# A change to a kernel

A Trainium2 kernel in raw Bass. Each change is traced through the code before it is run; then its result is given, and at the end why.

## The inputs

From the reference program:

~~~python
kernel_name = 'mk_conv_attn_hybrid_d2_conv_nhwc768_r4_fec9df'
~~~

The reference program's inputs, by name, type and shape:

~~~text
x: float32 [4, 16, 16, 192]
L0_conv_gate_w: float32 [8, 192]
L0_conv_fc1_w: float32 [8, 512, 192]
L0_conv_fc1_b: float32 [8, 512]
L0_conv_fc2_w: float32 [8, 192, 512]
L0_conv_fc2_b: float32 [8, 192]
L0_conv_w1_w: float32 [512, 192]
L0_conv_w1_b: float32 [512]
L0_conv_w3_w: float32 [512, 192]
L0_conv_w3_b: float32 [512]
L0_conv_w2_w: float32 [192, 512]
L0_conv_w2_b: float32 [192]
L1_attn_w_qkv: float32 [576, 192]
L1_attn_w_out: float32 [192, 192]
L1_attn_b_out: float32 [192]
L1_ffn_w_gate: float32 [192, 16]
L1_ffn_expert_bias: float32 [16]
L1_ffn_wg: float32 [16, 192, 384]
L1_ffn_wu: float32 [16, 192, 384]
L1_ffn_wd: float32 [16, 384, 192]
L1_ffn_swg: float32 [192, 384]
L1_ffn_swu: float32 [192, 384]
L1_ffn_swd: float32 [384, 192]
~~~

## The kernel

This version passes the check below. Parts that the changes do not touch are left out, as marked.

~~~python
from contextlib import ExitStack
import numpy as np
import concourse.bass as bass
from concourse import mybir
ALU = mybir.AluOpType
ACT = mybir.ActivationFunctionType
AXX = mybir.AxisListType.X
F32 = mybir.dt.float32
F32R = mybir.dt.float32r
I32 = mybir.dt.int32
U32 = mybir.dt.uint32
P = 128
IMAGES, TOKENS_IMG = 4, 256
T = IMAGES * TOKENS_IMG
NT = T // P
C = 192
CH = 96
NCH = C // CH
GROUP = C // 32
HEADS, D = 12, 16
HG = 32
HPC = P // HG
HC = HEADS // HPC
QKC = 2 * HC
HALF = T // 2
TOPK = 2
# ... lines 27 to 30 left out
EMPTY_ROW = 8192
C_IDENT = 0
C_GAVG = C_IDENT + P
C_TRI = C_GAVG + CH
C_IOTA = C_TRI + P
C_MASK = C_IOTA + P
C_TOK1 = C_MASK + TOKENS_IMG
C_BLK = C_TOK1 + TOPK * NT
C_SUBT = C_BLK + NB1 + 1
C_SUM = C_SUBT + NT * E1
C_LOW = C_SUM + HPC
C_ALL = C_LOW + 1
def constants():
# ... lines 44 to 55 left out
    c[:E1, C_SUBT:C_SUBT + NT * E1] = np.tile(e[:, None] < e[None, :], (1, NT))
# ... lines 57 to 61 left out
        self.l, self.E, self.NB, self.I, self.IC, self.hid = n, experts, blocks, inner, inner // P, hid
# ... lines 63 to 96 left out
        self.sum_ready = sem(f"L{n}_sum_ready")
def build(nc, d, out):
    with ExitStack() as ctx:
        def sb(name, shape, dt=F32):
            return ctx.enter_context(nc.sbuf_tensor(name, shape, dt))
        def sem(name):
            return ctx.enter_context(nc.semaphore(name))
        bank = ctx.enter_context(nc.psum_tensor("bank", [P, 8, 512], F32))
        xn_rows = [nc.dram_tensor(f"xn_rows{l}", [T, C], F32).ap() for l in range(2)]
        y_rows = [nc.dram_tensor(f"y_rows{l}", [TOPK * T, C], F32).ap() for l in range(2)]
        def by_tile(ap):
            return ap.rearrange("(j p) c -> p j c", p=P)
# ... lines 109 to 117 left out
        minus_low = const[:, C_LOW:C_LOW + 1]
        ones = sb("ones", [P, P])
        with nc.sbuf_tensor("w_first", [P, E1 * NCH * 2 * I1], F32) as w_first:
            pass
        wg_up = w_first[0:CH, :].rearrange("p (e k g i) -> p e k g i", e=E1, k=NCH, g=2)
# ... lines 123 to 150 left out
        q_parts = sb("q_parts", [P, HC, T], F32R)
        k_high = sb("k_high", [P, HC, T], F32R)
        k_low = sb("k_low", [P, HC, T], F32R)
# ... lines 154 to 157 left out
        def w_parts(k, c, m):
            o = NCH * QKC * P + k * C if c is None else (k * QKC + c) * P
            return w_high[:, o:o + m], w_low[:, o:o + m]
        w_second = sb("w_second", [P, E1 * (I1 // P) * C])
        fc2 = w_second[:, 0:E0 * (I0 // P) * C]
        per_expert = NCH * 2 * I1
        EARLY = a // per_expert
        MIDDLE = (a + 3 * HC * T) // per_expert
        fc2_b = w_second[:, E0 * (I0 // P) * C:(E0 * (I0 // P) + E0) * C]
        w2_b = w_second[:, (E0 * (I0 // P) + E0) * C:(E0 * (I0 // P) + E0 + 1) * C]
        with nc.sbuf_tensor("scratch", [P, 4096], F32) as scratch:
            pass
        with nc.sbuf_tensor("xn_high", [P, NCH, T], F32R) as xn_high:
            with nc.sbuf_tensor("xn_low", [P, NCH, T], F32R) as xn_low:
# ... lines 172 to 175 left out
        TABLES = TOPK * NT * (P + 2 * (NB1 + 1))
        sb("behind_tables", [P, 4096 - TABLES])
        def scratch_at(o, *dims):
            n = int(np.prod(dims))
            ap = scratch[:, o:o + n]
            return ap.rearrange("p (a b) -> p a b", a=dims[0]) if len(dims) == 2 else ap.rearrange(
                "p (a b c) -> p a b c", a=dims[0], b=dims[1])
# ... lines 183 to 211 left out
        SCAN_PAD = NT // 2
        scan = sb("scan", [P, 3, SCAN_PAD + NT, E1])
        before = sb("before", [P, NT + 1, E1])
# ... lines 215 to 236 left out
        def y_back_at(ap, tiles):
            return ap.rearrange("p (k j c) -> p k j c", k=TOPK, j=tiles)
        y_back = [[y_back_at(w_first[:, o:o + TOPK * NT // 2 * C], NT // 2)
                   for o in (E0 * NCH * I0, E0 * NCH * I0 + NCH * 2 * I0 + (I0 // P) * (C + T))],
                  [y_back_at(w_first[:, o:o + TOPK * NT // 4 * C], NT // 4)
                   for o in range(0, TOPK * NT * C, TOPK * NT // 4 * C)]]
        diag_w = scratch_at(0, TOPK * NT, P)
        neg_max = sb("neg_max", [P, 4, 4])
        exp_sum = sb("exp_sum", [P, 4, 4])
        exp_inv = sb("exp_inv", [P, 2, 4])
        o_inv = sb("o_inv", [P, 2, HPC])
        o_inv_wide = act_h[:, 0:2 * P].rearrange("p (a g d) -> p a g d", a=2, g=HPC)
        q_high = [act_h, hid_t]
        e1 = [scratch_at(1024 * i, 4, TOKENS_IMG) for i in range(3)]
        p2_t = [scratch_at(3072, 4, TOKENS_IMG),
                xn_t_room[:, 0, :].rearrange("p (a b) -> p a b", a=4),
                g_room[:].rearrange("p a (b c) -> p (a b) c", b=2)]
        s_const, s_gate0, s_sh0, s_fc1, s_fc2 = (sem(n) for n in (
            "const_loaded", "gate0_loaded", "shared0_loaded", "fc1_loaded", "fc2_loaded"))
        s_attw, s_gate1, s_sh1, s_w1a, s_w1b = (sem(n) for n in (
            "out_w_loaded", "gate1_loaded", "shared1_loaded", "gate_up_loaded", "down_loaded"))
        s_x = [sem(f"x_loaded_chunk{k}") for k in range(NCH)]
        s_qkvw, w_high_ready, w_low_ready, xn_low_ready = (
            sem("qkv_w_loaded"), sem("qkv_w_high_ready"), sem("qkv_w_low_ready"), sem("xn_low_ready"))
        s_w13, s_tables = sem("w13_loaded"), sem("tables_loaded")
        filled = sem("fills_done")
# ... lines 263 to 268 left out
        tp_ps = sem("norm_transposed_in_psum")
        tp_out = sem("norm_transposes_copied")
# ... lines 271 to 273 left out
        for l, (E, NB, I) in enumerate(((E0, NB0, I0), (E1, NB1, I1))):
            layers.append(Layer(l, E, NB, I, (hid0, hid1)[l], sem))
        L0, L1 = layers
        qk_ps, v_ps, v_out = sem("qk_in_psum"), sem("v_in_psum"), sem("v_copied")
        high_ready, parts_ready = sem("qk_high_part_ready"), sem("qk_parts_ready")
        sc_ps, nmax_ready, e1_ready, att_ready = (
            sem("scores_in_psum"), sem("neg_max_ready"), sem("exp_ready"), sem("att_ready"))
        att_t_ps, p2_ready, av_ps = sem("att_t_in_psum"), sem("p2_ready"), sem("av_in_psum")
        o_raw_ready, sums_ps, inv_ready, wide_ready, spread_ps = (
            sem("o_raw_ready"), sem("sums_in_psum"), sem("inverse_sums_ready"), sem("inverse_sums_repeated"),
            sem("inverse_sums_in_psum"))
        o_ready, proj_ps, x_new = sem("o_ready"), sem("proj_in_psum"), sem("x_updated")
        out_done = sem("out_stored")
        def chained(eng, s):
            n = [0]
            def step(ins):
                n[0] += 1
                ins.then_inc(s, 1)
            def join():
                eng.wait_ge(s, n[0])
            def go(ins):
                step(ins)
                join()
            return step, join, go
        N_HEADS = IMAGES * HEADS
        N_PAIRS = N_HEADS // 2
        N_CHUNKS = N_HEADS // HPC
        PAIRS_CHUNK = HPC // 2
        VALUES, SUMS, SPREAD, PROJECT = 1, 2, 3, 4
        def chunk_at(p, lag):
            c = (p - lag + 1) // PAIRS_CHUNK - 1
            return None if (p - lag + 1) % PAIRS_CHUNK or c < 0 or c >= N_CHUNKS else c
        def image_at(p):
            c = chunk_at(p, PROJECT)
            return c // HC if c is not None and c % HC == HC - 1 else None
        STEPS = range(N_PAIRS + PROJECT)
        SUMS_AT = TOKENS_IMG
        PASSES = ((0, 0), (1, 0), (0, 1))
        plan = {
            0: (["logits", (0, 0), (0, 1), "rows", (1, 0), "count", (1, 1), "rank", (2, 0), "expert", (2, 1), (3, 0),
                 (3, 1), "slots", (4, 0), (4, 1), (5, 0), (5, 1), (6, 0), (6, 1), "first rows", (7, 0), (7, 1)],
                ["top2", 0, "pads", 1, "ended", "expert", "blocks", "places", 2, "slots", 3, "weights", 4, "diag0", 5,
                 "diag1", 6, 7]),
            1: ([(2, 0), "count", (2, 1), "rank", (3, 0), "expert", (3, 1), (4, 0), (4, 1), (5, 0), "slots",
                 (5, 1), "out0", "out1", "out2", "first rows"],
                [0, "top2", 1, "pads", 2, "ended", "expert", "blocks", "places", 3, "slots", 4, 5, "weights"]),
        }
        SUM_BANKS = ((0, 3, 4, 5, 6, 7, 3, 4), (2, 3, 4, 0, 5, 6, 7, 1))
        def sum_at(L, j):
            return bank[:, SUM_BANKS[L.l][j], 0:C]
        SECOND_HALF = 3
        def bc(ap, axis, shape):
            return ap.unsqueeze(axis).to_broadcast(shape)
        block = ctx.enter_context(nc.Block())
        def bring_back(eng, L, k):
            for i in range(2):
                eng.wait_ge(L.scattered[i], 16 * ((L.NB + 1 - i) // 2))
            parts = len(y_back[L.l])
            for q in range(parts):
                eng.dma_start(y_back[L.l][q][:, k], by_tile(y_rows[L.l])
                              [:, k * NT + q * NT // parts:k * NT + (q + 1) * NT // parts]).then_inc(L.y_in[q], 16)
        @block.sync
        def _(sp):
# ... lines 337 to 351 left out
            sp.dma_start(by_tile(xn_rows[0]), xn_tok[:]).then_inc(xn_stored, 16)
            sp.dma_start(wqkv[:, 0:NCH * QKC * P], d["wqk"].rearrange("p k c m -> p (k c m)")).then_inc(s_qkvw, 16)
            sp.dma_start(wqkv[:, NCH * QKC * P:], d["wv"].rearrange("p k c -> p (k c)")).then_inc(s_qkvw, 16)
            sp.dma_start(gate_w[1][0:CH], d["gate1"]).then_inc(s_gate1, 16)
            sp.dma_start(gate_w[1][CH:CH + 1, 1, :], d["bias1"]).then_inc(s_gate1, 16)
            sp.dma_start(sh1[:], d["sh1"]).then_inc(s_sh1, 16)
            sp.dma_start(sh1d[:], d["sh1d"]).then_inc(s_sh1, 16)
            bring_back(sp, L0, 0)
            for s in L0.y_in[0:2]:
                sp.wait_ge(s, 16 * TOPK)
            sp.dma_start(wo, d["wo"]).then_inc(s_attw, 16)
            for e in range(EARLY):
                sp.dma_start(wg_up[:, e], d["gate_up"][:, e]).then_inc(s_w1a, 16)
            sp.wait_ge(x_biased, 1)
            sp.dma_start(w_second[:], d["down"]).then_inc(s_w1b, 16)
            sp.wait_ge(sc_ps, N_PAIRS)
            for e in range(EARLY, MIDDLE):
                sp.dma_start(wg_up[:, e], d["gate_up"][:, e]).then_inc(s_w1a, 16)
            sp.wait_ge(xn_tok_ready, 2 * NT)
            sp.dma_start(by_tile(xn_rows[1]), xn_tok[:]).then_inc(xn_stored, 16)
            for e in range(MIDDLE, E1):
                sp.dma_start(wg_up[:, e], d["gate_up"][:, e]).then_inc(s_w1a, 16)
            bring_back(sp, L1, 0)
            for q in range(4):
                t = slice(q * NT // 4, (q + 1) * NT // 4)
                sp.wait_ge(L1.sum_ready, (q + 1) * NT // 4)
                sp.dma_start(by_tile(out)[:, t], x_tok[:, t]).then_inc(out_done, 16)
            sp.wait_ge(out_done, 16 * 4)
        def pool_blocks(pool, L):
            pool.wait_ge(L.slots_ready, 1)
            pool.wait_ge(xn_stored, 16 * (L.l + 1))
            def gather(b):
                pool.indirect_dma_start(
                    rows[b % 2][:], None, xn_rows[L.l],
                    bass.IndirectOffsetOnAxis(slot_tok[:, b:b + 1].bitcast(U32), 0),
                    bounds_check=T - 1, oob_is_err=False).then_inc(L.rows_in[b % 2], 16)
            def scatter(b):
                pool.wait_ge(L.y_ready, b + 1)
                pool.indirect_dma_start(
                    y_rows[L.l], bass.IndirectOffsetOnAxis(slot_row[:, b:b + 1].bitcast(U32), 0), y[b % 2][:], None,
                    bounds_check=TOPK * T - 1, oob_is_err=False).then_inc(L.scattered[b % 2], 16)
            AHEAD = 4
# ... lines 394 to 403 left out
        def _(pool):
# ... lines 405 to 412 left out
            pool.wait_ge(x_tok_in, 32)
            nc.gpsimd.tensor_tensor(x_tok[:], x_tok[:], bc(w2_b, 1, [P, NT, C]), ALU.add).then_inc(x_biased, 1)
            pool_blocks(pool, L0)
            for c in range(N_CHUNKS):
# ... lines 417 to 423 left out
        def tp_bank(which, n):
            return 6 + n % 2 if which == 0 else (1, 2, 6, 7)[n] if which == 1 else (1, 2, 0, 7)[n]
        def act_norm_transposes(act, which, pairs):
            for n in pairs:
                act.wait_ge(tp_ps, which * (NT // 2) + n + 1)
                src = bank[:, tp_bank(which, n), :]
                if which == 0:
                    ins = nc.scalar.copy(xn_tok[:, 2 * n:2 * n + 2, :],
                                         src[:, 0:2 * C].rearrange("p (j c) -> p j c", c=C))
                else:
                    ins = nc.scalar.copy((xn_high if which == 1 else xn_t)[0:CH, :, 2 * n * P:(2 * n + 2) * P],
                                         src[0:CH].rearrange("p (k t) -> p k t", k=NCH))
                ins.then_inc(tp_out, 1)
        def act_std(act, which, half):
            act.wait_ge(var_ready, 2 * which + half)
            tiles = tok_rstd[:, half * NT // 2:(half + 1) * NT // 2]
            nc.scalar.sqrt(tiles, tiles).then_inc(std_ready, 1)
        def act_shared(act, L, s):
            ic = s % L.IC
            act.wait_ge(L.sh_a_ps, s + 1)
            if s >= 2:
                act.wait_ge(L.sh_h_ready, s - 1)
            if L.l == 0:
                ins = nc.scalar.activation(g_sh[s % 2][:], bank[:, 4 + s % 2, :], ACT.Gelu,
                                           bias=b13[:, 0, ic:ic + 1])
            else:
                ins = nc.scalar.activation(g_sh[s % 2][:], bank[:, 4 + s % 2, :], ACT.Silu)
            ins.then_inc(L.sh_g_ready, 1)
        def act_rows(act, L, b):
            act.wait_ge(L.rows_t_ps, b + 1)
            nc.scalar.copy(rows_t[0:CH], bank[0:CH, 0, 0:NCH * P].rearrange("p (k t) -> p k t", k=NCH)
                           ).then_inc(L.rows_t_ready, 1)
        def act_block(act, L, b):
            act.wait_ge(L.first_ps, b + 1)
            if L.l == 0:
                nc.scalar.activation(act_h[:], bank[:, 5, :], ACT.Gelu).then_inc(L.hid_ready, 1)
            else:
                if not isinstance(b, int) or b > 0:
                    act.wait_ge(L.hid_ready, b)
                nc.scalar.activation(act_g[:], bank[:, 5, 0:I1], ACT.Silu).then_inc(L.gate_act, 1)
        def act_blocks(act, L):
# ... lines 465 to 468 left out
            if L.l == 0:
                act.wait_ge(s_qkvw, 32)
                nc.scalar.copy(w_high, wqkv).then_inc(w_high_ready, 1)
            with act.Fori(0, (L.NB - 1) // 2) as i:
                for u in range(2):
# ... lines 474 to 477 left out
        def _(act):
            act.wait_ge(var_ready, 1)
            nc.scalar.sqrt(grp_rstd[:], grp_rstd[:]).then_inc(std_ready, 1)
            for s in range(2 * L0.IC):
                act_shared(act, L0, s)
                if s == 0:
                    act_norm_transposes(act, 0, range(NT // 2))
                if s == 3:
                    act.wait_ge(L0.gap_ready, 1)
                    nc.scalar.activation(gap_e[:], gap[:], ACT.Exp).then_inc(L0.gap_exp, 1)
                if s == 6:
                    act_rows(act, L0, 0)
            act_blocks(act, L0)
            bring_back(act, L0, 1)
            act_std(act, 1, 0)
            act_norm_transposes(act, 1, (0, 1))
            act_std(act, 1, 1)
            for n in range(2 * QKC):
                c, half = n % QKC, n // QKC
                if n == SECOND_HALF:
                    act_norm_transposes(act, 1, (2, 3))
                act.wait_ge(qk_ps, n + 1)
                if c < HC:
                    if n >= 2:
                        act.wait_ge(parts_ready, n - 1)
                    ins = nc.scalar.copy(q_high[n % 2][:].bitcast(F32R), bank[:, n % 6, :])
                else:
                    ins = nc.scalar.mul(k_high[:, c - HC, half * HALF:(half + 1) * HALF], bank[:, n % 6, :],
                                        D ** -0.5)
                ins.then_inc(high_ready, 1)
            def exp_scores(p):
                act.wait_ge(nmax_ready, p + 1)
                if p >= 3:
                    act.wait_ge(att_t_ps, p - 2)
                for q in range(4):
                    ins = nc.scalar.activation(e1[p % 3][:, q, :], bank[:, 2 * (p % 2) + q // 2, (q % 2) * 256:(q % 2 + 1) * 256],
                                               ACT.Exp, bias=neg_max[:, p % 4, q:q + 1],
                                               accum_out=exp_sum[:, p % 4, q:q + 1])
                ins.then_inc(e1_ready, 1)
            def exp_att(p):
                act.wait_ge(att_t_ps, p + 1)
                if p >= 3:
                    act.wait_ge(av_ps, (p - 3) // PAIRS_CHUNK + 1)
                nc.scalar.activation(p2_t[p % 3].rearrange("p a b -> p (a b)"),
                                     bank[:, 4:6, :].rearrange("p a b -> p (a b)"), ACT.Exp).then_inc(p2_ready, 1)
            def out_copy(c):
                act.wait_ge(av_ps, c + 1)
                if c >= 2:
                    act.wait_ge(o_ready, c - 1)
                nc.scalar.copy(o_raw[:, c % 2, :], bank[:, 6, 0:TOKENS_IMG]).then_inc(o_raw_ready, 1)
            act.wait_ge(v_ps, NT // 2)
            exp_scores(0)
            exp_scores(1)
            for p in STEPS:
                if p + 2 < N_PAIRS:
                    exp_scores(p + 2)
                if chunk_at(p, VALUES) is not None:
                    out_copy(chunk_at(p, VALUES))
                if p < N_PAIRS:
                    exp_att(p)
            act_std(act, 2, 0)
            act_norm_transposes(act, 2, (0, 1))
            act_std(act, 2, 1)
            act_shared(act, L1, 0)
            act_norm_transposes(act, 2, (2, 3))
            for s in range(1, 2 * L1.IC):
                act_shared(act, L1, s)
            act.wait_ge(L1.gap_ready, 1)
# ... lines 546 to 549 left out
        def _(dve):
            v = nc.vector
            step, join, go = chained(dve, dve_c)
            for k in range(NCH):
                dve.wait_ge(s_x[k], 16)
                for img in range(IMAGES):
                    step(v.bn_stats(chan_stats[:, k * IMAGES + img, :],
                                    x_t[:, k, img * TOKENS_IMG:(img + 1) * TOKENS_IMG]))
            join()
            for n in range(NCH * IMAGES):
                v.bn_aggr(chan_mv[:, n, :], chan_stats[:, n, :]).then_inc(chan_ready, 1)
            dve.wait_ge(gmean_ps, 1)
            go(v.tensor_copy(grp_mean[:], bank[0:CH, 0, 0:NCH * IMAGES]))
            go(v.tensor_tensor(chan_dev[:], chan_mv[:, :, 0], grp_mean[:], ALU.subtract))
            go(v.tensor_tensor(chan_dev[:], chan_dev[:], chan_dev[:], ALU.mult))
            v.tensor_tensor(chan_dev[:], chan_dev[:], chan_mv[:, :, 1], ALU.add).then_inc(dev_ready, 1)
            dve.wait_ge(gvar_ps, 1)
            v.tensor_scalar(grp_rstd[:], bank[0:CH, 0, 64:64 + NCH * IMAGES], 1e-5, None, ALU.add
                            ).then_inc(var_ready, 1)
            dve.wait_ge(std_ready, 1)
            go(v.reciprocal(grp_rstd[:], grp_rstd[:]))
            for img in range(IMAGES):
                for k in range(NCH):
                    n = k * IMAGES + img
                    span = slice(img * TOKENS_IMG, (img + 1) * TOKENS_IMG)
                    v.tensor_scalar(xn_t[0:CH, k, span], x_t[:, k, span], grp_mean[:, n:n + 1],
                                    grp_rstd[:, n:n + 1], ALU.subtract, ALU.mult).then_inc(xn_t_ready, 1)
            def route(L, stage):
                E, NBP = L.E, L.NB + 1
# ... lines 579 to 638 left out
                elif stage == "expert":
                    dve.wait_ge(L.expert_ps, 1)
                    for g, size in enumerate(L.sizes):
                        v.tensor_scalar(blk_weights[:, g, 0:NBP], bank[0:1, 3, 264:264 + NBP], float(E - 1),
                                        float(size), ALU.min, ALU.mult).then_inc(L.expert_ready, 1)
                elif stage == "blocks":
                    n = TOPK * NT
# ... lines 646 to 674 left out
            def add_tile(L, j):
                dve.wait_ge(L.sum_ps, j + 1)
                if L.l == 0 and j == 0:
                    dve.wait_ge(x_biased, 1)
                v.tensor_tensor(x_tok[:, j, :], x_tok[:, j, :], sum_at(L, j), ALU.add).then_inc(L.sum_ready, 1)
            def w_low_parts():
                dve.wait_ge(w_high_ready, 1)
                for q in range(4):
                    q = slice(q * qkv_size // 4, (q + 1) * qkv_size // 4)
                    v.tensor_tensor(w_low[:, q], wqkv[:, q], w_high[:, q].bitcast(F32), ALU.subtract
                                    ).then_inc(w_low_ready, 1)
            def hid_copy(L, b):
                dve.wait_ge(L.hid_t_ps, b + 1)
                v.tensor_copy(hid_t[:, 0:L.I], bank[:, 7, 0:L.I]).then_inc(L.hid_t_ready, 1)
            def product(L, b):
                dve.wait_ge(L.up_ps, b + 1)
                dve.wait_ge(L.gate_act, b + 1)
                v.tensor_tensor(act_h[:, 0:I1], bank[:, 6, 0:I1], act_g[:], ALU.mult).then_inc(L.hid_ready, 1)
            def result(L, b, u, turn):
                if L.l == 0:
                    at = dve.value_load(blk_weights[0:1, 2, bass.ds(b, 1)], min_val=0, max_val=(E0 - 1) * C)
                dve.wait_ge(L.y_ps, b + 1)
                if not isinstance(turn, int) or turn > 0:
                    dve.wait_ge(L.scattered[u], turn * 16)
                if L.l:
                    ins = v.tensor_copy(y[u][:], bank[:, 1, 0:C])
                else:
                    ins = v.tensor_tensor(y[u][:], bank[:, 1, 0:C], fc2_b[:, bass.ds(at, C)], ALU.add)
                ins.then_inc(L.y_ready, 1)
            def blocks(L):
# ... lines 705 to 731 left out
                result(L, L.NB - 1, (L.NB - 1) % 2, (L.NB - 1) // 2)
            def ln_stats(half):
                tiles = range(half * NT // 2, (half + 1) * NT // 2)
                for j in tiles:
                    step(v.bn_stats(tok_stats[:, j, :], x_tok[:, j, :]))
                join()
                for j in tiles:
                    step(v.bn_aggr(tok_mv[:, j, :], tok_stats[:, j, :]))
                join()
                t = slice(tiles[0], tiles[-1] + 1)
                v.tensor_scalar(tok_rstd[:, t], tok_mv[:, t, 1], 1e-5, None, ALU.add).then_inc(var_ready, 1)
            def ln_rows(which, half):
                tiles = range(half * NT // 2, (half + 1) * NT // 2)
                t = slice(tiles[0], tiles[-1] + 1)
                dve.wait_ge(std_ready, 2 * which + half)
                go(v.reciprocal(tok_rstd[:, t], tok_rstd[:, t]))
                for j in tiles:
                    v.tensor_scalar(xn_tok[:, j, :], x_tok[:, j, :], tok_mv[:, j, 0:1], tok_rstd[:, j:j + 1],
                                    ALU.subtract, ALU.mult).then_inc(xn_tok_ready, 1)
            def stage(L, s):
                if isinstance(s, int):
                    shared(L, s)
                else:
                    route(L, s)
            for s in plan[0][1]:
                stage(L0, s)
            blocks(L0)
            for j in range(NT // 2):
                add_tile(L0, j)
            dve.wait_ge(L0.sum_ready, NT // 2)
            ln_stats(0)
            ln_rows(1, 0)
            def xn_low_parts(pairs):
                for n in pairs:
                    dve.wait_ge(tp_out, NT // 2 + n + 1)
                    t = slice(2 * n * P, (2 * n + 2) * P)
                    v.tensor_tensor(xn_low[0:CH, :, t], bank[0:CH, tp_bank(1, n), :].rearrange("p (k t) -> p k t", k=NCH),
                                    xn_high[0:CH, :, t].bitcast(F32), ALU.subtract).then_inc(xn_low_ready, 1)
            for j in range(NT // 2, NT):
                add_tile(L0, j)
                if j == NT - 2:
                    xn_low_parts((0, 1))
            dve.wait_ge(L0.sum_ready, NT)
            ln_stats(1)
            ln_rows(1, 1)
            for n in range(2 * QKC):
                c, half = n % QKC, n // QKC
                if n == SECOND_HALF:
                    xn_low_parts((2, 3))
                span = slice(half * HALF, (half + 1) * HALF)
                dve.wait_ge(high_ready, n + 1)
                if c < HC:
                    ins = v.scalar_tensor_tensor(q_parts[:, c, span], q_high[n % 2][:], minus_low,
                                                 bank[:, n % 6, :], ALU.mult, ALU.add)
                else:
                    ins = v.scalar_tensor_tensor(k_low[:, c - HC, span], bank[:, n % 6, :], D ** -0.5,
                                                 k_high[:, c - HC, span].bitcast(F32), ALU.mult, ALU.subtract)
                ins.then_inc(parts_ready, 1)
            def neg_maximum(p):
                dve.wait_ge(sc_ps, p + 1)
                b = 2 * (p % 2)
                v.tensor_reduce(neg_max[:, p % 4, :], bank[:, b:b + 2, :].rearrange("p b (a k) -> p (b a) k", a=2),
                                AXX, ALU.max, negate=True).then_inc(nmax_ready, 1)
            dve.wait_ge(filled, 1)
            for n in range(NT // 2):
                dve.wait_ge(v_ps, n + 1)
                v.tensor_copy(v_tok[:, 2 * n:2 * n + 2, :, 0:D].rearrange("p j h d -> p (j h) d"),
                              bank[:, 6 + n % 2, 0:2 * C].rearrange("p (m d) -> p m d", d=D)
# ... lines 800 to 802 left out
            def attention(p):
                dve.wait_ge(e1_ready, p + 1)
                go(v.reciprocal(exp_inv[:, p % 2, :], exp_sum[:, p % 4, :]))
                for q in range(4):
                    ins = v.scalar_tensor_tensor(e1[p % 3][:, q, :], e1[p % 3][:, q, :], exp_inv[:, p % 2, q:q + 1],
                                                 mask, ALU.mult, ALU.mult)
                    if q < 3:
                        step(ins)
                ins.then_inc(att_ready, 1)
            def invert_sums(c):
                dve.wait_ge(sums_ps, c + 1)
                if c:
                    dve.wait_ge(wide_ready, c)
                v.reciprocal(o_inv[:].rearrange("p a h -> p (a h)"),
                             bank[:, 6, SUMS_AT:SUMS_AT + 2 * HPC]).then_inc(inv_ready, 1)
            def out_norm(c):
                dve.wait_ge(spread_ps, c + 1)
                if c >= HC:
                    dve.wait_ge(proj_ps, c // HC)
                v.tensor_tensor(o_t[:, c % HC, :], o_raw[:, c % 2, :], bank[:, 7, 0:TOKENS_IMG], ALU.mult
                                ).then_inc(o_ready, 1)
            def residual(img):
                dve.wait_ge(proj_ps, img + 1)
                go(v.tensor_tensor(x_tok[:, 2 * img:2 * img + 2, :], x_tok[:, 2 * img:2 * img + 2, :],
                                   bank[:, 7, 0:2 * C].rearrange("p (j c) -> p j c", c=C), ALU.add))
                dve.sem_inc(x_new, 1)
            neg_maximum(2)
            for p in STEPS:
                if p < N_PAIRS:
                    attention(p)
                if p == N_PAIRS:
                    ln_stats(0)
                if p == N_PAIRS + 2:
                    ln_rows(2, 0)
                if chunk_at(p, SUMS) is not None:
                    invert_sums(chunk_at(p, SUMS))
                if chunk_at(p, SPREAD) is not None:
                    out_norm(chunk_at(p, SPREAD))
                if p + 3 < N_PAIRS:
                    neg_maximum(p + 3)
                if image_at(p) is not None:
                    residual(image_at(p))
            ln_stats(1)
            ln_rows(2, 1)
# ... lines 847 to 852 left out
        def _(pe):
            def tile(j):
                return slice(j * P, (j + 1) * P)
            def route(L, stage):
                E, NBP = L.E, L.NB + 1
# ... lines 858 to 886 left out
            def logits(L, j):
                rows_k = CH + 1 if L.l else CH
                for k in range(NCH):
                    kr = rows_k if k == 1 else CH
                    ins = pe.matmul(bank[:, 3, j * L.E:(j + 1) * L.E], xn_t[0:kr, k, tile(j)],
                                    gate_w[L.l][0:kr, k, :], start=(k == 0), stop=(k == NCH - 1))
                if j % (NT // 2) == NT // 2 - 1:
                    ins.then_inc(L.logits_ps, 1)
            def shared(L, s, g):
                half, ic = s // L.IC, s % L.IC
                w = w13 if L.l == 0 else sh1
                bk, done = ((4, L.sh_a_ps), (1, L.sh_c_ps))[g]
                if s >= 2:
                    pe.wait_ge(L.sh_g_ready if g == 0 else L.sh_h_ready, s - 1)
                for k in range(NCH):
                    ins = pe.matmul(bank[:, bk + s % 2, :], w[:, k, g, ic * P:(ic + 1) * P],
                                    xn_t[0:CH, k, half * HALF:(half + 1) * HALF],
                                    start=(k == 0), stop=(k == NCH - 1))
                ins.then_inc(done, 1)
            def out_tile(L, j):
                w = w2 if L.l == 0 else sh1d[:]
                half = j // (NT // 2)
                pe.wait_ge(L.sh_h_ready, (half + 1) * L.IC)
                if j == 0:
                    pe.wait_ge(L.sh_g_ready, 2 * L.IC)
# ... lines 912 to 922 left out
            def add_experts(L, j):
                pe.wait_ge(L.diag_ready, TOPK * NT)
                tiles = NT // len(y_back[L.l])
                pe.wait_ge(L.y_in[j // tiles], 16 * TOPK)
                for k in range(TOPK):
                    ins = pe.matmul(sum_at(L, j), diag_w[:, k * NT + j, :], y_back[L.l][j // tiles][:, k, j % tiles, :],
                                    start=False, stop=(k == TOPK - 1))
                ins.then_inc(L.sum_ps, 1)
            def rows_transpose(L, b, u, n):
                pe.wait_ge(L.rows_in[u], (n + 1) * 16)
                for k in range(NCH):
                    ins = pe.transpose(bank[0:CH, 0, tile(k)], rows[u][:, k * CH:(k + 1) * CH], ident)
                ins.then_inc(L.rows_t_ps, 1)
            def weights(L, b, g):
                tensor, size = (w_first, w_second)[g], L.sizes[g]
                start = pe.value_load(blk_weights[0:1, g, bass.ds(b, 1)], min_val=0, max_val=(L.E - 1) * size)
                def part(rows, o, n):
                    return tensor[0:rows, o:o + (L.E - 1) * size + n][:, bass.ds(start, n)]
                return part
            def first(L, b, w):
# ... lines 943 to 949 left out
                else:
                    for g, done in enumerate((L.first_ps, L.up_ps)):
                        for k in range(NCH):
                            ins = pe.matmul(bank[:, 5 + g, 0:I1], rows_t[0:CH, k, :], w(CH, (k * 2 + g) * I1, I1),
                                            start=(k == 0), stop=(k == NCH - 1))
                        ins.then_inc(done, 1)
            def hid_transpose(L, b):
                pe.wait_ge(L.hid_ready, b + 1)
                for ic in range(L.IC):
                    ins = pe.transpose(bank[:, 7, tile(ic)], act_h[:, tile(ic)], ident)
                ins.then_inc(L.hid_t_ps, 1)
            def second(L, b, w, first_block=False):
                pe.wait_ge(L.hid_t_ready, b + 1)
                if not first_block:
                    pe.wait_ge(L.y_ready, b)
                for ic in range(L.IC):
                    ins = pe.matmul(bank[:, 1, 0:C], hid_t[:, tile(ic)],
                                    w(P, ic * C, C),
                                    start=(ic == 0), stop=(ic == L.IC - 1))
                ins.then_inc(L.y_ps, 1)
            def blocks(L):
# ... lines 971 to 977 left out
                else:
                    pe.wait_ge(s_w1a, 16 * E1)
                    pe.wait_ge(s_w1b, 16)
                first(L, 0, w0)
# ... lines 982 to 1003 left out
            pe.wait_ge(s_const, 16)
            pe.wait_ge(chan_ready, NCH * IMAGES)
            pe.matmul(bank[0:CH, 0, 0:NCH * IMAGES], gavg, chan_mv[:, :, 0], start=True, stop=True
                      ).then_inc(gmean_ps, 1)
# ... lines 1008 to 1011 left out
            def stage(L, s):
                if isinstance(s, tuple):
                    if L.l == 0 and s == (0, 0):
                        pe.wait_ge(s_w13, 32)
                    if L.l == 0 and s[0] in (0, L.IC):
                        pe.wait_ge(xn_t_ready, NCH * IMAGES // 2 * (s[0] // L.IC + 1))
                    shared(L, *s)
                elif s == "first rows":
# ... lines 1020 to 1028 left out
                elif s == "rows":
                    for n in range(NT // 2):
# ... lines 1031 to 1036 left out
                        ins.then_inc(tp_ps, 1)
                else:
                    route(L, s)
            for s in plan[0][0]:
                stage(L0, s)
            blocks(L0)
            def norm_transposes(which, half):
                for n in (2 * half, 2 * half + 1):
                    pe.wait_ge(xn_tok_ready, (which - 1) * NT + 2 * (n + 1))
                    for k in range(NCH):
                        for m in range(2):
                            ins = pe.transpose(bank[0:CH, tp_bank(which, n), (k * 2 + m) * P:(k * 2 + m + 1) * P],
                                               xn_tok[:, 2 * n + m, k * CH:(k + 1) * CH], ident)
                    ins.then_inc(tp_ps, 1)
            for j in range(6):
                out_tile(L0, j)
            for j in range(6):
                add_experts(L0, j)
            pe.wait_ge(L0.sum_ready, 2)
            out_tile(L0, 6)
            add_experts(L0, 6)
            norm_transposes(1, 0)
            pe.wait_ge(L0.sum_ready, 3)
            out_tile(L0, 7)
            add_experts(L0, 7)
            pe.wait_ge(xn_low_ready, 2)
            pe.wait_ge(w_low_ready, 4)
            for n in range(2 * QKC):
                c, half = n % QKC, n // QKC
                if n == SECOND_HALF:
                    norm_transposes(1, 1)
                    pe.wait_ge(L0.sum_ready, NT)
                if n == QKC:
                    pe.wait_ge(xn_low_ready, 4)
                if n >= 6:
                    pe.wait_ge(parts_ready, n - 5)
                for k in range(NCH):
                    w, x = w_parts(k, c, P), [a[0:CH, k, half * HALF:(half + 1) * HALF] for a in (xn_high, xn_low)]
                    for g, h in PASSES:
                        ins = pe.matmul(bank[:, n % 6, :], w[g], x[h], start=(k == 0 and (g, h) == PASSES[0]),
                                        stop=(k == NCH - 1 and (g, h) == PASSES[-1]))
                ins.then_inc(qk_ps, 1)
            def scores(p):
                pair, img = (2 * p, 2 * p + 1), 2 * p // HEADS
                if p >= 2:
                    pe.wait_ge(e1_ready, p - 1)
                for qt in range(2):
                    q0 = img * TOKENS_IMG + qt * P
                    for part in (k_high, k_low):
                        for m in pair:
                            h = m % HEADS
                            r = slice(HG * (h % HPC), HG * (h % HPC + 1))
                            ins = pe.matmul(bank[:, m % 4, qt * 256:(qt + 1) * 256], q_parts[r, h // HPC, q0:q0 + P],
                                            part[r, h // HPC, img * TOKENS_IMG:(img + 1) * TOKENS_IMG],
                                            start=(part is k_high), stop=(part is k_low))
                ins.then_inc(sc_ps, 1)
            for n in range(NT // 2):
                if n >= 2:
                    pe.wait_ge(v_out, n - 1)
                for m in range(2):
                    for k in range(NCH):
                        w, x = w_parts(k, None, C), [a[0:CH, k, tile(2 * n + m)] for a in (xn_high, xn_low)]
                        for g, h in PASSES:
                            ins = pe.matmul(bank[:, 6 + n % 2, m * C:(m + 1) * C], x[h], w[g],
                                            start=(k == 0 and (g, h) == PASSES[0]),
                                            stop=(k == NCH - 1 and (g, h) == PASSES[-1]))
                ins.then_inc(v_ps, 1)
            pe.wait_ge(parts_ready, 2 * QKC)
            scores(0)
            scores(1)
            pe.wait_ge(v_out, NT // 2)
            def att_transpose(p):
                pe.wait_ge(att_ready, p + 1)
                for m in range(2):
                    for kt in range(2):
                        for qt in range(2):
                            ins = pe.transpose(bank[:, 4 + m, (kt * 2 + qt) * P:(kt * 2 + qt + 1) * P],
                                               e1[p % 3][:, 2 * m + qt, tile(kt)], ident)
                ins.then_inc(att_t_ps, 1)
            def weigh_values(c):
                pe.wait_ge(p2_ready, PAIRS_CHUNK * (c + 1))
                if c:
                    pe.wait_ge(o_raw_ready, c)
                    pe.wait_ge(inv_ready, c)
                img = c // HC
                for kt in range(2):
                    for g in range(HPC):
                        p = c * PAIRS_CHUNK + g // 2
                        ins = pe.matmul(bank[g * HG:(g + 1) * HG, 6, 0:TOKENS_IMG],
                                        v_tok[:, 2 * img + kt, (c % HC) * HPC + g, :], p2_t[p % 3][:, 2 * (g % 2) + kt, :],
                                        start=(kt == 0), stop=(kt == 1))
                ins.then_inc(av_ps, 1)
            def sums_by_token(c):
                pe.wait_ge(o_raw_ready, c + 1)
                for qt in range(2):
                    o = SUMS_AT + qt * HPC
                    ins = pe.matmul(bank[:, 6, o:o + HPC], o_raw[:, c % 2, tile(qt)], sum_row,
                                    start=True, stop=True)
                ins.then_inc(sums_ps, 1)
            def spread_inverses(c):
                pe.wait_ge(wide_ready, c + 1)
                if c and c % HC == 0:
                    pe.wait_ge(x_new, c // HC)
                elif c:
                    pe.wait_ge(o_ready, c)
                for qt in range(2):
                    ins = pe.transpose(bank[:, 7, tile(qt)], o_inv_wide[:, qt].rearrange("p g d -> p (g d)"), ident)
                ins.then_inc(spread_ps, 1)
            def project(img):
                pe.wait_ge(o_ready, HC * (img + 1))
                if img == 0:
                    pe.wait_ge(s_attw, 16)
                for qt in range(2):
                    for k in range(HC):
                        ins = pe.matmul(bank[:, 7, qt * C:(qt + 1) * C], o_t[:, k, tile(qt)], wo[:, k, :],
                                        start=(k == 0), stop=(k == HC - 1))
                ins.then_inc(proj_ps, 1)
            def chunk_stages(p):
                if p:
                    pe.wait_ge(p2_ready, min(p, N_PAIRS))
                stages = ((SPREAD, spread_inverses), (VALUES, weigh_values), (SUMS, sums_by_token))
                for lag, stage_of in stages:
                    if chunk_at(p, lag) is not None:
                        stage_of(chunk_at(p, lag))
                if image_at(p) is not None:
                    project(image_at(p))
            def keep_busy(n):
                for _ in range(n):
                    pe.matmul(bank[:, 4, 0:TOKENS_IMG], ident, mask, start=True, stop=True)
            scores(2)
            for p in range(N_PAIRS):
                if p + 3 < N_PAIRS:
                    scores(p + 3)
                chunk_stages(p)
                if chunk_at(p, VALUES) is None and image_at(p) is None:
                    keep_busy(2 if p < 3 else 1)
                att_transpose(p)
            chunk_stages(N_PAIRS)
            keep_busy(2)
            chunk_stages(N_PAIRS + 1)
            keep_busy(2)
            norm_transposes(2, 0)
            chunk_stages(N_PAIRS + 2)
            keep_busy(1)
# ... lines 1181 to 1188 left out
            shared(L1, 1, 0)
            pe.wait_ge(x_new, IMAGES)
            norm_transposes(2, 1)
            shared(L1, 1, 1)
            pe.wait_ge(tp_out, NT // 2 * 3)
# ... lines 1194 to 1202 left out
_OUT = ((4, 16, 16, C), "float32")
def kernel(**inputs):
# ... lines 1205 to 1207 left out
    def chunks(w):
        return w.reshape(NCH, CH, -1).transpose(1, 0, 2)
    x = a["x"].reshape(T, C)
    qkv = a["L1_attn_w_qkv"].reshape(3, HEADS, D, C)
    qk = np.stack([qkv[0:2], qkv[0:2]], 2)
    wo = np.zeros((HC, HPC, HG, C), np.float32)
# ... lines 1214 to 1242 left out
    d = {k: nc.dram_tensor(f"in_{k}", v.shape, mybir.dt.from_np(v.dtype), kind="ExternalInput").ap()
         for k, v in arrays.items()}
    out = nc.dram_tensor("out_0", (T, C), F32, kind="ExternalOutput").ap()
# ... lines 1246 to 1249 left out
~~~

## The check

Each version is built for the chip and then run in the instruction-level simulator with its race detector on. The run must end, and the outputs must be finite and agree with the reference within bounds. A version can fail by a data race, a semaphore race, a deadlock, NaN or inf, wrong values, a read of memory that it has not written, or a refusal by the build. The simulator fills memory that was never written with NaN and refuses most reads of bytes that still belong to an earlier tile. The race detector takes semaphore waits and drains, with what follows from them, as order. Queue order serves between TensorE's matmuls and transposes, except in the row-tile case below; on another engine it does not order a compute instruction's write after an earlier compute instruction's read, whatever the distance. It also counts as data races, when nothing orders them, two engines on one PSUM bank and 32-partition quadrant, reads included; two matmuls from different row tiles of one tiling mode into one bank and quadrant; and two Pool instructions in which different Q7 cores both read or both write the same 16 partitions, the cores being counted from each operand's start partition. A wait on an engine's compute instruction covers its earlier compute instructions. Most reads of SBUF or PSUM bytes last written under another tensor's name are refused, padding included.

## Change 1, to the kernel above

~~~diff
--- before.py
+++ after.py
@@ -247,8 +247,11 @@
         o_inv = sb("o_inv", [P, 2, HPC])
         o_inv_wide = act_h[:, 0:2 * P].rearrange("p (a g d) -> p a g d", a=2, g=HPC)
         q_high = [act_h, hid_t]
-        e1 = [scratch_at(1024 * i, 4, TOKENS_IMG) for i in range(3)]
-        p2_t = [scratch_at(3072, 4, TOKENS_IMG),
+        def early_at(o):
+            return w_first[:, o:o + 4 * TOKENS_IMG].rearrange("p (a b) -> p a b", a=4)
+        e1 = [early_at(4 * TOKENS_IMG * i) for i in range(3)]
+        LATE = -(-4 * 4 * TOKENS_IMG // per_expert)
+        p2_t = [early_at(3 * 4 * TOKENS_IMG),
                 xn_t_room[:, 0, :].rearrange("p (a b) -> p a b", a=4),
                 g_room[:].rearrange("p a (b c) -> p (a b) c", b=2)]
         s_const, s_gate0, s_sh0, s_fc1, s_fc2 = (sem(n) for n in (
@@ -307,6 +310,12 @@
             c = chunk_at(p, PROJECT)
             return c // HC if c is not None and c % HC == HC - 1 else None
         STEPS = range(N_PAIRS + PROJECT)
+        QK_ORDER = [(c, 0) for c in range(QKC)] + [(c + HC * k, 1) for c in range(HC) for k in range(2)]
+        QK_STEPS = (0, 1, 3, 5, 7, 11)
+        def qk_bank(i):
+            return i if i < QKC else 7
+        def qk_at(p):
+            return QKC + QK_STEPS.index(p) if p in QK_STEPS else None
         SUMS_AT = TOKENS_IMG
         PASSES = ((0, 0), (1, 0), (0, 1))
         plan = {
@@ -360,12 +369,15 @@
             for s in L0.y_in[0:2]:
                 sp.wait_ge(s, 16 * TOPK)
             sp.dma_start(wo, d["wo"]).then_inc(s_attw, 16)
-            for e in range(EARLY):
+            for e in range(LATE, EARLY):
                 sp.dma_start(wg_up[:, e], d["gate_up"][:, e]).then_inc(s_w1a, 16)
             sp.wait_ge(x_biased, 1)
             sp.dma_start(w_second[:], d["down"]).then_inc(s_w1b, 16)
             sp.wait_ge(sc_ps, N_PAIRS)
             for e in range(EARLY, MIDDLE):
+                sp.dma_start(wg_up[:, e], d["gate_up"][:, e]).then_inc(s_w1a, 16)
+            sp.wait_ge(av_ps, N_CHUNKS)
+            for e in range(LATE):
                 sp.dma_start(wg_up[:, e], d["gate_up"][:, e]).then_inc(s_w1a, 16)
             sp.wait_ge(xn_tok_ready, 2 * NT)
             sp.dma_start(by_tile(xn_rows[1]), xn_tok[:]).then_inc(xn_stored, 16)
@@ -492,19 +504,22 @@
             act_std(act, 1, 0)
             act_norm_transposes(act, 1, (0, 1))
             act_std(act, 1, 1)
-            for n in range(2 * QKC):
-                c, half = n % QKC, n // QKC
-                if n == SECOND_HALF:
-                    act_norm_transposes(act, 1, (2, 3))
-                act.wait_ge(qk_ps, n + 1)
+            def high_part(i):
+                c, half = QK_ORDER[i]
+                act.wait_ge(qk_ps, i + 1)
                 if c < HC:
-                    if n >= 2:
-                        act.wait_ge(parts_ready, n - 1)
-                    ins = nc.scalar.copy(q_high[n % 2][:].bitcast(F32R), bank[:, n % 6, :])
+                    b = i % 2 if i < QKC else 1
+                    if i >= 2:
+                        act.wait_ge(parts_ready, i - 1 if i < QKC else i)
+                    ins = nc.scalar.copy(q_high[b][:].bitcast(F32R), bank[:, qk_bank(i), :])
                 else:
-                    ins = nc.scalar.mul(k_high[:, c - HC, half * HALF:(half + 1) * HALF], bank[:, n % 6, :],
+                    ins = nc.scalar.mul(k_high[:, c - HC, half * HALF:(half + 1) * HALF], bank[:, qk_bank(i), :],
                                         D ** -0.5)
                 ins.then_inc(high_ready, 1)
+            for i in range(QKC):
+                if i == SECOND_HALF:
+                    act_norm_transposes(act, 1, (2, 3))
+                high_part(i)
             def exp_scores(p):
                 act.wait_ge(nmax_ready, p + 1)
                 if p >= 3:
@@ -533,6 +548,8 @@
                     exp_scores(p + 2)
                 if chunk_at(p, VALUES) is not None:
                     out_copy(chunk_at(p, VALUES))
+                if qk_at(p) is not None:
+                    high_part(qk_at(p))
                 if p < N_PAIRS:
                     exp_att(p)
             act_std(act, 2, 0)
@@ -774,19 +791,21 @@
             dve.wait_ge(L0.sum_ready, NT)
             ln_stats(1)
             ln_rows(1, 1)
-            for n in range(2 * QKC):
-                c, half = n % QKC, n // QKC
-                if n == SECOND_HALF:
-                    xn_low_parts((2, 3))
+            def low_part(i):
+                c, half = QK_ORDER[i]
                 span = slice(half * HALF, (half + 1) * HALF)
-                dve.wait_ge(high_ready, n + 1)
+                dve.wait_ge(high_ready, i + 1)
                 if c < HC:
-                    ins = v.scalar_tensor_tensor(q_parts[:, c, span], q_high[n % 2][:], minus_low,
-                                                 bank[:, n % 6, :], ALU.mult, ALU.add)
+                    ins = v.scalar_tensor_tensor(q_parts[:, c, span], q_high[i % 2 if i < QKC else 1][:], minus_low,
+                                                 bank[:, qk_bank(i), :], ALU.mult, ALU.add)
                 else:
-                    ins = v.scalar_tensor_tensor(k_low[:, c - HC, span], bank[:, n % 6, :], D ** -0.5,
+                    ins = v.scalar_tensor_tensor(k_low[:, c - HC, span], bank[:, qk_bank(i), :], D ** -0.5,
                                                  k_high[:, c - HC, span].bitcast(F32), ALU.mult, ALU.subtract)
                 ins.then_inc(parts_ready, 1)
+            for i in range(QKC):
+                if i == SECOND_HALF:
+                    xn_low_parts((2, 3))
+                low_part(i)
             def neg_maximum(p):
                 dve.wait_ge(sc_ps, p + 1)
                 b = 2 * (p % 2)
@@ -834,6 +853,8 @@
                     ln_stats(0)
                 if p == N_PAIRS + 2:
                     ln_rows(2, 0)
+                if qk_at(p) is not None:
+                    low_part(qk_at(p))
                 if chunk_at(p, SUMS) is not None:
                     invert_sums(chunk_at(p, SUMS))
                 if chunk_at(p, SPREAD) is not None:
@@ -1061,25 +1082,30 @@
             add_experts(L0, 7)
             pe.wait_ge(xn_low_ready, 2)
             pe.wait_ge(w_low_ready, 4)
-            for n in range(2 * QKC):
-                c, half = n % QKC, n // QKC
-                if n == SECOND_HALF:
-                    norm_transposes(1, 1)
-                    pe.wait_ge(L0.sum_ready, NT)
-                if n == QKC:
-                    pe.wait_ge(xn_low_ready, 4)
-                if n >= 6:
-                    pe.wait_ge(parts_ready, n - 5)
+            def queries_keys(i):
+                c, half = QK_ORDER[i]
+                if i >= QKC:
+                    pe.wait_ge(parts_ready, i)
+                    done = sum(2 * c + 1 + SPREAD <= QK_STEPS[i - QKC] for c in range(N_CHUNKS))
+                    if done:
+                        pe.wait_ge(o_ready, done)
                 for k in range(NCH):
                     w, x = w_parts(k, c, P), [a[0:CH, k, half * HALF:(half + 1) * HALF] for a in (xn_high, xn_low)]
                     for g, h in PASSES:
-                        ins = pe.matmul(bank[:, n % 6, :], w[g], x[h], start=(k == 0 and (g, h) == PASSES[0]),
+                        ins = pe.matmul(bank[:, qk_bank(i), :], w[g], x[h], start=(k == 0 and (g, h) == PASSES[0]),
                                         stop=(k == NCH - 1 and (g, h) == PASSES[-1]))
                 ins.then_inc(qk_ps, 1)
+            for i in range(QKC):
+                if i == SECOND_HALF:
+                    norm_transposes(1, 1)
+                    pe.wait_ge(L0.sum_ready, NT)
+                queries_keys(i)
             def scores(p):
                 pair, img = (2 * p, 2 * p + 1), 2 * p // HEADS
                 if p >= 2:
                     pe.wait_ge(e1_ready, p - 1)
+                chunk = 2 * p % HEADS // HPC
+                pe.wait_ge(parts_ready, HC + 1 + chunk if 2 * img < IMAGES else QKC + 2 * (chunk + 1))
                 for qt in range(2):
                     q0 = img * TOKENS_IMG + qt * P
                     for part in (k_high, k_low):
@@ -1093,6 +1119,8 @@
             for n in range(NT // 2):
                 if n >= 2:
                     pe.wait_ge(v_out, n - 1)
+                if n == NT // 4:
+                    pe.wait_ge(xn_low_ready, 4)
                 for m in range(2):
                     for k in range(NCH):
                         w, x = w_parts(k, None, C), [a[0:CH, k, tile(2 * n + m)] for a in (xn_high, xn_low)]
@@ -1101,7 +1129,7 @@
                                             start=(k == 0 and (g, h) == PASSES[0]),
                                             stop=(k == NCH - 1 and (g, h) == PASSES[-1]))
                 ins.then_inc(v_ps, 1)
-            pe.wait_ge(parts_ready, 2 * QKC)
+            pe.wait_ge(parts_ready, QKC)
             scores(0)
             scores(1)
             pe.wait_ge(v_out, NT // 2)
@@ -1139,6 +1167,8 @@
                     pe.wait_ge(x_new, c // HC)
                 elif c:
                     pe.wait_ge(o_ready, c)
+                done = sum(p < 2 * c + 1 + SPREAD for p in QK_STEPS)
+                pe.wait_ge(parts_ready, QKC + done)
                 for qt in range(2):
                     ins = pe.transpose(bank[:, 7, tile(qt)], o_inv_wide[:, qt].rearrange("p g d -> p (g d)"), ident)
                 ins.then_inc(spread_ps, 1)
@@ -1158,6 +1188,8 @@
                 for lag, stage_of in stages:
                     if chunk_at(p, lag) is not None:
                         stage_of(chunk_at(p, lag))
+                if qk_at(p) is not None:
+                    queries_keys(qk_at(p))
                 if image_at(p) is not None:
                     project(image_at(p))
             def keep_busy(n):
@@ -1168,7 +1200,7 @@
                 if p + 3 < N_PAIRS:
                     scores(p + 3)
                 chunk_stages(p)
-                if chunk_at(p, VALUES) is None and image_at(p) is None:
+                if chunk_at(p, VALUES) is None and image_at(p) is None and qk_at(p) is None:
                     keep_busy(2 if p < 3 else 1)
                 att_transpose(p)
             chunk_stages(N_PAIRS)
~~~

### Trace

1. The hunks, in order.
 - Buffers: `e1` and `p2_t[0]` move from `scratch` to `w_first[:, 0:4096]`, and `LATE` is new.
 - Helpers: `QK_ORDER`, `QK_STEPS`, `qk_bank`, `qk_at`.
 - SP: experts 0..LATE-1 load after `av_ps` reaches `N_CHUNKS`.
 - ACT: `high_part(i)`, six before the v stage and six inside the pair loop, the late ones from bank 7, the queries through `hid_t`.
 - DVE: `low_part(i)`, split the same way.
 - PE: `queries_keys(i)` with new `parts_ready` and `o_ready` waits. `scores` gains a `parts_ready` wait. `xn_low_ready >= 4` moves into the v loop at `n == NT // 4`. The wait before `scores(0)` becomes `QKC`. `spread_inverses` waits on `parts_ready`. `chunk_stages` calls the late groups, and `keep_busy` is skipped there.

2. Constants: HC=3, QKC=6, N_PAIRS=24, N_CHUNKS=12, PAIRS_CHUNK=2, NT=8. `chunk_at` puts VALUES at p=2c+2, SUMS at 2c+3, SPREAD at 2c+4, PROJECT at 2c+5. Projections fall at p=9, 15, 21, 27. The late order is (0,1),(3,1),(1,1),(4,1),(2,1),(5,1) at p=0,1,3,5,7,11.

3. Do the new buffers collide? `scratch` holds 4096 words, and `xn_high` plus `xn_low` hold 2·2048 words in that place, which must now survive to p=11. The old `e1` and `p2_t[0]` filled all 4096 words, so the move frees them. The plan runs shared stages to 2·IC-1 = 7 and 5, so I0=512, I1=384, per_expert=1536 and LATE=ceil(4096/1536)=3. Experts 0..EARLY-1 were formerly loaded before attention, so that span had no other user then. `a` is not printed, so EARLY >= 3 cannot be formed from the printed lines. Each e1 slot is written by ACT before DVE and PE read it, under the name `w_first`.

4. Can the LATE loads overwrite live e1 or p2? `av_ps` reaches 12 in `weigh_values(11)` at p=24, after `att_transpose(23)` on PE. The DVE and ACT writes were waited for through `att_ready` and `p2_ready`. The load count is (EARLY-3)+(MIDDLE-EARLY)+3+(E1-MIDDLE)=E1, which matches `pe.wait_ge(s_w1a, 16 * E1)`. This is ordered.

5. Does `scores` read finished parts? Images 0 and 1 wait for 4, 5, 6 by chunk: q chunk 0 is item 0 and k chunk 0 is item 3, so 4 is right. Image 2 starts at p=12 and waits for 8, items 6 and 7. `scores(14)` waits for 10, and `scores(16)` for 12, issued at p=13 after the group of p=11. All counts agree.

6. Bank 7 in the pair loop.
 - Group 6 at p=0 follows `v_out >= 4`, so the v reads are over.
 - Group 9 at p=5 has done=1 and waits `o_ready >= 1`, which is out_norm(0).
 - Group 10 at p=7 waits for 2.
 - Group 11 at p=11 waits for 4; `spread_inverses(3)` had already waited `x_new >= 1`, which ends the projection of p=9.
 - In the other direction, spread(0) waits for 9, spread(1) for 10, spread(2) and spread(3) for 11, and spread(4) for 12, so each late read is finished.
 - ACT reads before DVE through `high_ready`.

7. Can the late groups deadlock? At p=0 PE issues scores(3), needing `e1_ready >= 2`, then group 6. ACT runs exp_scores(2), which needs neg_maximum(2), already ahead of the DVE loop, and then high_part(6). DVE runs attention(0), then low_part(6). At p=5 ACT needs nmax 8, produced at the end of DVE's p=4, and out_norm(0) precedes it. At p=11 PE's SUMS(4) needs out_copy(4) from ACT's p=10. No cycle appears.

8. `q_high`: late queries use buffer 1, `hid_t`. high_part(8) waits `parts_ready >= 8`, covering the read by low_part(6), and high_part(6) waits for 6. `act_h` holds `o_inv_wide` and is avoided. Where `o_raw` and `o_t` lie is left out, so it is not judged.

9. Next come the waits lost with the old query/key loop. It held `if n == QKC: pe.wait_ge(xn_low_ready, 4)`, `n >= 6: parts_ready n-5`, and stood ahead of the v loop. The new first half, i=0..5, has only `norm_transposes(1, 1)` and `L0.sum_ready >= 8` at i=3. Banks 0..5 are each written once, so the removed bank wait is unnecessary there. `xn_low_ready >= 4` also ordered something else: which banks did the second transposes use?

10. `tp_bank(1, n)` is `(1, 2, 6, 7)[n]`, and `norm_transposes(1, 1)` runs n=2 and 3, so it writes banks 6 and 7 and raises `tp_ps`. ACT then copies `src = bank[:, tp_bank(which, n), :]` into `xn_high`, raising `tp_out`. DVE's `xn_low_parts((2, 3))` reads `bank[0:CH, tp_bank(1, n), :]`, raising `xn_low_ready` to 3 and 4. These read banks 6 and 7, partitions 0..95.

11. PE next, from i=3: `sum_ready >= 8`, queries_keys(3), (4), (5) with no wait because `i >= QKC` is false, then v with n=0. `if n >= 2` is false and `if n == NT // 4` is n==2, so nothing waits. It writes `bank[:, 6 + n % 2, m * C:(m + 1) * C]`, bank 6 columns 0..383, on all partitions. n=1 writes bank 7 likewise, still without a wait. Only n=2 waits for `xn_low_ready >= 4`.

12. Could another wait order these reads before the write? `L0.sum_ready >= 8` comes from add_tile, before DVE's ln_stats(1) and ln_rows(1,1), hence before xn_low_parts((2,3)). `xn_tok_ready` inside the transposes precedes them. `tp_out` and `high_ready` are not waited for by PE here, and `parts_ready >= 6` comes only after the v loop. Nothing closes it: a PE write to bank 6 is unordered against an ACT read and a DVE read of the same bytes. The Trainium skill's PSUM page states that such accesses to one bank and quadrant are not arbitrated and raise an error, with wrong data for the reader.

13. Are the v operands themselves ready? n=0 and 1 read tiles 0..3 of half 0, covered by `xn_low_ready >= 2`, and n=2 and 3 follow the moved wait. The placement serves the operands only, leaving the banks open.

14. Weighing: the late schedule, bank 7 in the loop, and the e1 move are ordered as far as printed. The missing order between the v matmuls n=0,1 and the reads of the transposes in banks 6 and 7 exists on every schedule and comes before the pair loop. Overwritten transposes could also give wrong values, but the race detector should report the unordered access first. A data race is expected.

Verdict before the run: it fails with a data race (chance of passing: 4 in 100).

### Result

The version failed with a data race.

~~~text
PsumBankConflict: PSUM bank conflict (core 0): PE WRITE(bank) and the earlier Activation READ(bank) both use PSUM bank 6, partitions 0-31, and nothing orders them: the earlier instruction is Activation instruction #72 and engine PE is only synchronized with Activation instructions through #68.
Prior Instruction I-703 : ACT TensorCopy wait:S[norm_transposed_in_psum]>=7 out=[dt.float32r@xn_high_set+512:[[2048, 96], [1024, 2], [1, 256]]] in=[dt.float32@bank_set+3072:[[4096, 96], [1, 512]]]  update:S[norm_transposes_copied]++1
Current Instruction I-2612 :  PE Matmult out=[dt.float32@bank_set+3072:[[4096, 128], [1, 192]]] in=[dt.float32r@w_high_set+1536:[[1920, 96], [1, 192]], dt.float32r@xn_high_set:[[2048, 96], [1, 128]]] start_tensor_calc=True stop_tensor_calc=False tile_size=(128, 128) tile_position=(0, 0) 
~~~

## Trying a fix

Steps 10 to 12 found it. The message's ACT copy waits for `norm_transposed_in_psum` 7, the n=2 transpose in bank 6; the Matmult is v's n=0 at columns 0..191. Moving `xn_low_ready >= 4` to n=2 exposed both it and n=1's bank 7.

~~~diff
--- before.py
+++ after.py
@@ -1120,5 +1120,5 @@
                 if n >= 2:
                     pe.wait_ge(v_out, n - 1)
-                if n == NT // 4:
+                if n == 0:
                     pe.wait_ge(xn_low_ready, 4)
                 for m in range(2):
~~~

DVE raises `xn_low_ready` to 4 after waiting for `tp_out` 8, so the wait covers the ACT copies and DVE reads of banks 6 and 7 before v n=0. DVE reaches it after low_part(2), whose group PE has already issued, so no cycle forms. The remaining risk is a hidden fault in the unprinted places of `a`, `w_high`, `o_raw` or `o_t`; the printed late schedule holds. Chance of passing: 77 in 100.

The patched version passed the check.

The pass confirms that the moved wait orders the v writes to banks 6 and 7 after the ACT and DVE reads; the patched version was not run on a chip. The patch cures the fault. It orders slightly more than needed: n=0 needs only a count of 3 for bank 6, and could run beside the last part's read of bank 7. n=1 needs the 4 for bank 7 in any case.

## Why change 1 failed

The check's rule decides: two engines on one PSUM bank and quadrant need order. Before the change, `if n == QKC: pe.wait_ge(xn_low_ready, 4)` stood ahead of every v matmul and guarded operands and banks alike. The old loop's `parts_ready` waits, from a count of 4 at n=9, covered the same reads, since DVE runs `xn_low_parts((2, 3))` before its fourth part. The change took these away from before the v loop too, so moving the one wait alone would not have exposed the banks. The Trainium skill's PSUM page says that colliding readers mostly get wrong data, so results on a chip can be wrong, also by plain overwriting of transposes not yet copied; the failing version was not run on a chip.

The trace in hindsight. The forecast before the first run was right, by the cause that the message reports. Steps 10 to 12 decided it and hold. The DVE read that step 12 adds is not named by the message; it follows from `xn_low_parts((2, 3))`. Step 3 rests on left-out lines for `a` and `EARLY`, and infers that the early span had no other user; step 8 leaves `o_raw` and `o_t` open. The patched version keeps those parts unchanged, so its pass settles these doubts, and those on bank 7 and deadlock in steps 6 and 7, for this check only.

To carry over. When a loop is shortened or a wait moved later, list everything the old wait ordered: here it guarded PSUM banks 6 and 7 still being read by ACT and DVE, besides the operands in `xn_high` and `xn_low`.
